# A change to a kernel

A Trainium2 kernel in raw Bass for eight cores. Each change is traced through the code before it is run; then its result is given, and at the end why.

## The inputs

From the reference program:

~~~python
kernel_name = 'mk_recurrent_d1_jaxref_2048_8c30a0'
def setup_inputs(seed: int = 0):
    np.random.seed(seed)
    _w = jnp.asarray
    def _L0_attn_setup():
        import jax, jax.numpy as jnp
        import numpy as np
        B, S, H, D = (2, 4096, 16, 128)
        HID = H * D
        C = 128
        EPS = 1e-06
        key = jax.random.key(seed)
        ks = jax.random.split(key, 9)
        sc = 0.02
        w = lambda k: jax.random.normal(k, (HID, HID), jnp.float32) * sc
        return {'x': jax.random.normal(ks[0], (B, S, HID), jnp.float32), 'Wq': w(ks[1]), 'bq': jnp.zeros((HID,), jnp.float32), 'Wk': w(ks[2]), 'bk': jnp.zeros((HID,), jnp.float32), 'Wv': w(ks[3]), 'bv': jnp.zeros((HID,), jnp.float32), 'Wo': w(ks[4]), 'bo': jnp.zeros((HID,), jnp.float32)}
    _L0_attn_in = _L0_attn_setup()
    def _L0_ffn_setup():
        import jax, jax.numpy as jnp
        import numpy as np
        EPS = 1e-05
        key = jax.random.key(seed)
        k1, k2 = jax.random.split(key)
        B, S, D_IN, D_OUT = (8, 2048, 2048, 2048)
        x = jax.random.normal(k1, (B, S, D_IN), dtype=jnp.float32)
        W = jax.random.normal(k2, (D_IN, D_OUT), dtype=jnp.float32)
        ln_w = jnp.ones((D_IN,), dtype=jnp.float32)
        ln_b = jnp.zeros((D_IN,), dtype=jnp.float32)
        return {'x': x, 'W': W, 'ln_w': ln_w, 'ln_b': ln_b}
    _L0_ffn_in = _L0_ffn_setup()
    _d = {
        "L0_attn_x": _L0_attn_in["x"],
        "L0_attn_Wq": _L0_attn_in["Wq"],
        "L0_attn_bq": _L0_attn_in["bq"],
        "L0_attn_Wk": _L0_attn_in["Wk"],
        "L0_attn_bk": _L0_attn_in["bk"],
        "L0_attn_Wv": _L0_attn_in["Wv"],
        "L0_attn_bv": _L0_attn_in["bv"],
        "L0_attn_Wo": _L0_attn_in["Wo"],
        "L0_attn_bo": _L0_attn_in["bo"],
        "L0_ffn_W": _L0_ffn_in["W"],
        "L0_ffn_ln_w": _L0_ffn_in["ln_w"],
        "L0_ffn_ln_b": _L0_ffn_in["ln_b"],
    }
    _x0 = _d["L0_attn_x"]
    _d["L0_attn_x"] = jax.random.normal(jax.random.fold_in(jax.random.key(seed), 1), (8, 4096, 2048), dtype=_x0.dtype)
    del _x0
    return _d
~~~

## The kernel

This version passes the check below. Parts that the changes do not touch are left out, as marked.

~~~python
import numpy as np
import ml_dtypes
from contextlib import ExitStack
import concourse.bass as bass
import concourse.mybir as mybir
from concourse.bass_utils import run_bass_kernel_spmd
F32 = mybir.dt.float32
BF16 = mybir.dt.bfloat16
AF = mybir.ActivationFunctionType
ALU = mybir.AluOpType
AX = mybir.AxisListType.X
S = 4096
D = 2048
H = 16
T = 1024
NP = S // T
NT = D // 128
MT = T // 128
EPS_LN = 1e-5
EPS_AT = 1e-6
N_CORES = 8
NG = 160
QK0 = 32
FO0 = 96
NCHUNK = 20
LAST_SLOT = 69
NB = 3
VP = 258
VM = H // 2 * VP
HC = 129
SCALE_SLOT = 18
def tern_slot(hb):
    return 21 + 2 * hb
TERN_AT = {tern_slot(hb): hb for hb in range(32)}
C_AT = {tern_slot(8 * n + 7) + 2: n for n in range(4)}
B_AT = {tern_slot(8 * n + 7) + 3: n for n in range(4)}
def abs_step(a):
    return 16 + 2 * a if a < 8 else QK0 + 2 * (a - 8) + 1
ABS_AT = {abs_step(a): a for a in range(16)}
def ln_step(p, m):
    if p == 0:
        return 122 + 4 * m
    return 5 + 6 * m if m < 4 else 108 + 12 * (m - 4)
LN_AT = [{ln_step(p, m): (p + 1) * MT + m for m in range(MT)} if p + 1 < NP else {}
         for p in range(NP)]
def x_step(p, m):
    return ln_step(p, m) - (5 if p == 0 or m < 4 else 6 if m == 4 else 10)
X_AT = [{x_step(p, m): (p + 1) * MT + m for m in range(MT)} if p + 1 < NP else {}
        for p in range(NP)]
def of_fo(i):
    n, m = divmod(i - FO0, 16)
    return n, m % 8, m >= 8
def turn_of_banks():
    turn = []
    for g in range(NP * NG):
        turn.append(("g", g))
        t = g - QK0
        if t == SCALE_SLOT:
            turn.append(("scale", 0))
        if t in C_AT:
            turn.append(("c", C_AT[t]))
        if t in B_AT:
            turn.append(("b", B_AT[t]))
    return turn
TURN = turn_of_banks()
PLACE = {what: k for k, what in enumerate(TURN)}
def v_ones_col(h):
    return h // 2 * VP + h % 2 * 129
def unit(p, h, s):
    return (p * H + h) * 2 + s
def slot_units(t):
    hh, r = divmod(t - 1, 4)
    def head(h, s):
        return (h, s) if 0 <= h < H else None
    if r == 0:
        return head(hh - 2, 1), head(hh - 1, 0), None
    if r == 1:
        return None, None, head(hh - 1, 0)
    if r == 2:
        return head(hh - 1, 0), head(hh - 1, 1), None
    return None, None, head(hh - 1, 1)
def build_nc():
    nc = bass.Bass("TRN2", target_bir_lowering=False, dynamic_dma_scratch_size=8192)
    x_in = nc.dram_tensor("x", [S, D], F32, kind="ExternalInput")
    y_out = nc.dram_tensor("y", [S, D], F32, kind="ExternalOutput")
    wv_in = nc.dram_tensor("w_v", [4, 128, 8192], F32, kind="ExternalInput")
    wqk_in = nc.dram_tensor("w_qk", [8, 128, 8192], F32, kind="ExternalInput")
    wo_in = nc.dram_tensor("w_o", [4, 128, 8192], F32, kind="ExternalInput")
    wf_in = nc.dram_tensor("w_f", [4, 128, 8192], F32, kind="ExternalInput")
    bq_in = nc.dram_tensor("b_q", [128, NT], F32, kind="ExternalInput")
    bk_in = nc.dram_tensor("b_k", [128, NT], F32, kind="ExternalInput")
    bv_in = nc.dram_tensor("b_v", [128, D], F32, kind="ExternalInput")
    bo_in = nc.dram_tensor("b_o", [128, D], F32, kind="ExternalInput")
    lnw_in = nc.dram_tensor("lnw", [128, NT], F32, kind="ExternalInput")
    lnb_in = nc.dram_tensor("lnb", [128, NT], F32, kind="ExternalInput")
    identb_in = nc.dram_tensor("identb", [128, 128], BF16, kind="ExternalInput")
    maskb_in = nc.dram_tensor("maskb", [128, 128], BF16, kind="ExternalInput")
    wscf = nc.dram_tensor("wscf", [4, 128, 8192], BF16, kind="Internal")
    with ExitStack() as ctx:
        e_ = ctx.enter_context
        def sb(name, shape, dt, cx=None):
            return (cx or ctx).enter_context(nc.sbuf_tensor(name, shape, dt))
# ... lines 103 to 131 left out
        with ExitStack() as cx:
# ... lines 133 to 143 left out
            with ExitStack() as cy:
                xln = [sb(f"xln{i}", [128, D], F32, cy) for i in range(2)]
                xn = [sb(f"xn{i}", [128, D], BF16, cy) for i in range(2)]
                big = [sb(f"big{i}", [128, MT * VM], BF16, cy) for i in range(2)]
                with ExitStack() as cz:
# ... lines 149 to 154 left out
        pj = [e_(nc.psum_tensor(f"pj{i}", [128, 512], F32)) for i in range(NB)]
        px = [e_(nc.psum_tensor(f"px{i}", [128, 512], F32)) for i in range(2)]
        pa = e_(nc.psum_tensor("pa", [128, 512], F32))
        po = e_(nc.psum_tensor("po", [128, 512], F32))
        pz = e_(nc.psum_tensor("pz", [128, 512], F32))
        pxt = [t.ap().bitcast(BF16) for t in px]
        ptr = pxt + [t.ap().bitcast(BF16) for t in (pa, po)]
        def sem(name):
            return e_(nc.semaphore(name))
# ... lines 164 to 166 left out
        s_x = [sem(f"x{i}") for i in range(4)]
        s_xt = [sem(f"xt{i}") for i in range(2)]
        s_xr = [sem(f"xr{i}") for i in range(4)]
        s_ys = [sem(f"ys{i}") for i in range(4)]
# ... lines 171 to 176 left out
        s_scl = sem("scl")
        s_tr = sem("tr")
        s_cmm = sem("cmm")
        s_bmm = sem("bmm")
# ... lines 181 to 187 left out
        s_wp = sem("wp")
        s_xc = sem("xc")
        s_c3 = sem("c3")
        s_cb = sem("cb")
# ... lines 192 to 207 left out
        s_bn = sem("bn")
        s_xn = sem("xn")
        s_ter = sem("ter")
        s_wsum = sem("wsum")
        s_thr = sem("thr")
        INI_ALL = 5 * 16
        def xbuf(p):
            return big[(2 * p) % 3]
        def vbuf(p):
            return big[(2 * p + 1) % 3]
        def outs(p, h, s):
            return bass.AP(vbuf(p), s * 4 * VM + h * 128,
                           [[MT * VM, 128], [VM, 4], [1, 128]])
        def kv_out(u, j):
            if j < 3:
                return px[u % 2][:, j * HC:(j + 1) * HC]
            return pz[:, u % 2 * HC:(u % 2 + 1) * HC]
        def o_out(j):
            if j < 3:
                return po[:, j * HC:(j + 1) * HC]
            return pz[:, 2 * HC:3 * HC]
        def blocks(ap):
            return ap.rearrange("p (j c) -> p j c", c=128)
        block = e_(nc.Block())
        @block.sync
        def _(sync):
            def load_first(m):
                if m >= 4:
                    sync.wait_ge(s_xn, m - 3)
                sync.dma_start(out=xfirst[m % 4][:, :],
                               in_=x_in[m * 128:(m + 1) * 128, :]
                               ).then_inc(s_x[m % 4], 16)
            def load_x(g):
                p, m = divmod(g, MT)
                if m == (0 if p == 1 else 4):
                    sync.wait_ge(s_nrm, p * 32)
                    for b in range(4):
                        sync.wait_ge(s_ot[b], 16 * 8 * p)
                sync.wait_ge(s_xn, g - 1)
                sync.dma_start(out=xln[g % 2][:, :],
                               in_=x_in[g * 128:(g + 1) * 128, :]
                               ).then_inc(s_x[g % 2], 16)
            def transpose_x(g):
                p, m = divmod(g, MT)
                if m == 0:
                    sync.wait_ge(s_mm, (p - 1) * NG)
                sync.wait_ge(s_xn, g + 1)
                sync.dma_start_transpose(
                    out=xbuf(p)[:, 0:NT * T].rearrange(
                        "p (i t) -> p i t", t=T)[:, :, m * 128:(m + 1) * 128],
                    in_=xn[g % 2][:, :]).then_inc(s_xt[g % 2], 16)
            def load_bias(p, e):
                k = p * 8 + e
                if 2 <= e < 6:
                    sync.wait_ge(s_vev, p * 32 + (e - 1) * 8)
                elif e >= 6:
                    sync.wait_ge(s_oev, p * 32 + (e - 5) * 8)
                elif p > 0:
                    sync.wait_ge(s_oev, (p - 1) * 32 + (e + 3) * 8)
                src = (bv_in, bo_in)[e // 4]
                n = e % 4
                sync.dma_start(
                    out=brow[k % 2][:, :],
                    in_=src[:, n * 512:(n + 1) * 512]
                    ).then_inc(s_br[k % 2], 16)
            def transpose_k(u, p, h, s):
                sync.wait_ge(s_kq, p * 64 + h * 4 + 2 + s + 1)
                if u >= 4:
                    sync.wait_ge(s_kv, u - 3)
                sync.dma_start_transpose(out=blocks(ktok[u % 4][:, :]),
                                         in_=kh[h % 2][:, s * 512:(s + 1) * 512]
                                         ).then_inc(s_kt[u % 4], 16)
            def transpose_out(u, p, h, s):
                sync.wait_ge(s_nrm, u + 1)
                sync.dma_start_transpose(out=outs(p, h, s), in_=otok[u % 4][:, :]
                                         ).then_inc(s_ot[u % 4], 16)
            def load_piece(k):
                n, q = divmod(k % 16, 4)
                if k < 2:
                    sync.wait_ge(s_xn, MT)
                elif k < 18:
                    sync.wait_ge(s_abs, k - 1)
                else:
                    sync.wait_ge(s_wst[k % 2], 16 * ((k - 16) // 2))
                sync.dma_start(out=stg[k % 2][:, :],
                               in_=wf_in[n, :, q * D:(q + 1) * D]
                               ).then_inc(s_stg[k % 2], 16)
            def store_piece(b):
                n, q = divmod(b, 4)
                sync.wait_ge(s_wp, 2 * b + 2)
                sync.dma_start(out=wscf[n, :, q * D:(q + 1) * D],
                               in_=wpr[b % 2][:, 0:D]
                               ).then_inc(s_wst[b % 2], 16)
            def ternary(i):
                t = i - QK0
                if i == 13:
                    sync.wait_ge(s_mm, 12)
                    load_piece(0)
                    load_piece(1)
                if i - 1 in ABS_AT:
                    load_piece(ABS_AT[i - 1] + 2)
                if t - 1 in TERN_AT and TERN_AT[t - 1] % 2 == 1:
                    store_piece(TERN_AT[t - 1] // 2)
                if t - 2 in TERN_AT and TERN_AT[t - 2] % 2 == 1:
                    b = TERN_AT[t - 2] // 2
                    if b < 14:
                        load_piece(b + 18)
            load_first(0)
            load_first(1)
            load_bias(0, 0)
            sync.wait_ge(s_w[0][1], 16)
            load_first(2)
            sync.wait_ge(s_w[0][2], 16)
            load_first(3)
            load_bias(0, 1)
            for m in range(4, MT):
                load_first(m)
            for p in range(NP):
                for i in range(NG):
                    if QK0 <= i <= QK0 + LAST_SLOT:
                        t = i - QK0
                        z = slot_units(t)[0]
                        if z:
                            transpose_out(unit(p, *z), p, *z)
                        if i < FO0 and t % 4 >= 2:
                            transpose_k(unit(p, t // 4, t % 2), p, t // 4, t % 2)
                    if p == 0:
                        ternary(i)
                    if i in (8, 16, 24, 32):
                        load_bias(p, i // 8 + 1)
                    if i in X_AT[p]:
                        load_x(X_AT[p][i])
                    if i - 2 in LN_AT[p] and p > 0:
                        transpose_x(LN_AT[p][i - 2])
                    if i < FO0:
                        continue
                    n, m, o = of_fo(i)
                    if o and m == 7:
                        if n < 2:
                            load_bias(p, 6 + n)
                        elif p + 1 < NP:
                            load_bias(p + 1, n - 2)
        @block.gpsimd
        def _(gpsimd):
            def load_chunk(c):
                p, ci = divmod(c, NCHUNK)
                sl = c % 3
                if c >= 3:
                    gpsimd.wait_ge(s_mm, 8 * (c - 2))
                if ci < 4:
                    src = wv_in[ci, :, :]
                elif ci < 12:
                    src = wqk_in[ci - 4, :, :]
                elif ci % 2 == 0:
                    n = (ci - 12) // 2
                    src = wscf[n, :, :]
                    if p == 0:
                        gpsimd.wait_ge(s_wst[0], 16 * (2 * n + 2))
                        gpsimd.wait_ge(s_wst[1], 16 * (2 * n + 2))
                else:
                    src = wo_in[(ci - 12) // 2, :, :]
                for j in range(4):
                    gpsimd.dma_start(out=ring[sl][:, j * D:(j + 1) * D],
                                     in_=src[:, j * D:(j + 1) * D]
                                     ).then_inc(s_w[sl][j], 16)
            def store_y(k):
                pn, m = divmod(k, 8)
                p, n = divmod(pn, 4)
                g = p * MT + m
                gpsimd.wait_ge(s_yd, k + 1)
                gpsimd.dma_start(
                    out=y_out[g * 128:(g + 1) * 128, n * 512:(n + 1) * 512],
                    in_=xy[k % 4][:, :]).then_inc(s_ys[k % 4], 16)
# ... lines 381 to 385 left out
            for p in range(NP):
                for i in range(NG):
                    c = p * NCHUNK + (i + 1) // 8 + 2
                    if i % 8 == 7 and c < NP * NCHUNK:
                        load_chunk(c)
                    k = p * NG + i - 1
                    if k > FO0 and (k % NG == NG - 1 or i - 1 >= FO0):
                        n, m, o = of_fo(k % NG)
                        if o:
# ... lines 395 to 399 left out
        def _(scalar):
            chain = 0
            def chained(i):
                nonlocal chain
                chain += 1
                i.then_inc(s_aseq, 1)
                scalar.wait_ge(s_aseq, chain)
            def ln_rs(g):
                i = g % 2
                p, m = divmod(g, MT)
                r2c = (p % 2) * MT + m
                scalar.wait_ge(s_bn, g + 1)
                chained(scalar.activation(lst[i][:, 0:1], mv[i][:, 1:2], AF.Ln,
                                          bias=eps_ln[:, :]))
                scalar.activation(lst[i][:, 1:2], lst[i][:, 0:1], AF.Exp, scale=-0.5
                                  ).then_inc(s_r, 1)
                chained(scalar.activation(lst[i][:, 2:3], lst[i][:, 0:1], AF.Exp,
                                          scale=-1.0))
                chained(scalar.activation(lst[i][:, 3:4], mv[i][:, 1:2], AF.Ln,
                                          bias=eps_ln[:, :], scale=lst[i][:, 2:3]))
                scalar.activation(r2[:, r2c:r2c + 1], lst[i][:, 3:4], AF.Exp,
                                  scale=-0.5).then_inc(s_r2, 1)
            def evict_qk(p, t):
                h, r = divmod(t, 4)
                j = p * 64 + t
                b = (bq, bk)[r // 2]
                scalar.wait_ge(s_mm, p * NG + QK0 + t + 1)
                bank = pj[PLACE["g", p * NG + QK0 + t] % NB]
                if j >= 2:
                    scalar.wait_ge(s_kq, j - 1)
                if p > 0 and t < 2:
                    scalar.wait_ge(s_yd, p * 32)
                scalar.activation(ee[j % 2][:, :], bank[:, :], AF.Exp,
                                  bias=b[:, h:h + 1])
                scalar.activation(er[j % 2][:, :], bank[:, :], AF.Relu,
                                  bias=b[:, h:h + 1]).then_inc(s_evq, 1)
            def state_first(u, h):
                if u % 2 == 1:
                    scalar.wait_ge(s_st, u)
                elif u >= 32:
                    scalar.wait_ge(s_st, u - 30)
                if u >= 2:
                    scalar.wait_ge(s_out, u - 1)
                scalar.copy(kvb[u % 2][:, 0:HC], state[:, h * HC:(h + 1) * HC]
                            ).then_inc(s_s0, 1)
            def state_rest(u):
                scalar.wait_ge(s_ch, u + 1)
                scalar.copy(kvb[u % 2][:, HC:4 * HC], ch[:, :]).then_inc(s_s13, 1)
            def attention(p, t):
                _, a, kv = slot_units(t)
                if a:
                    state_first(unit(p, *a), a[0])
                if kv:
                    state_rest(unit(p, *kv))
            def silu(p, n, m):
                j = (p * 4 + n) * 8 + m
                scalar.wait_ge(s_fev, j + 1)
                if j >= 8:
                    scalar.wait_ge(s_yd, j - 7)
                scalar.activation(sg[m][:, :], tf[j % 2][:, :], AF.Silu
                                  ).then_inc(s_silu, 1)
            def abs_piece(a):
                scalar.wait_ge(s_stg[a % 2], 16 * (a // 2 + 1))
                scalar.activation(stg[a % 2][:, :], stg[a % 2][:, :], AF.Abs,
                                  accum_out=wstat[:, a:a + 1]).then_inc(s_abs, 1)
            def weigh_piece(hb):
                b = hb // 2
                scalar.wait_ge(s_ter, hb + 1)
                for i in range(2):
                    c0 = (hb % 2) * 1024 + i * 512
                    k = (2 * hb + i) % 16
                    last = scalar.activation(
                        wpr[b % 2][:, c0:c0 + 512],
                        tern[b % 4][:, c0:c0 + 512], AF.Copy, scale=lnw[:, k:k + 1])
                last.then_inc(s_wp, 1)
            def ternary(i):
                t = i - QK0
                if i in ABS_AT:
                    abs_piece(ABS_AT[i])
                if t - 1 in TERN_AT:
                    weigh_piece(TERN_AT[t - 1])
                if t in C_AT:
                    n = C_AT[t]
                    scalar.wait_ge(s_cmm, n + 1)
                    if n > 0:
                        scalar.wait_ge(s_bmm, n)
                    scalar.copy(c3[0:3, :], pj[PLACE["c", n] % NB][0:3, :]
                                ).then_inc(s_c3, 1)
                if t in B_AT:
                    n = B_AT[t]
                    scalar.wait_ge(s_bmm, n + 1)
                    scalar.copy(c_b[:, n * 512:(n + 1) * 512],
                                pj[PLACE["b", n] % NB][:, :]).then_inc(s_cb, 1)
            def load_xr(p, n, m):
                k = (p * 4 + n) * 8 + m
                if k >= 4:
                    scalar.wait_ge(s_ys[k % 4], 16 * (k // 4))
                g = p * MT + m
                scalar.dma_start(out=xy[k % 4][:, :],
                               in_=x_in[g * 128:(g + 1) * 128, n * 512:(n + 1) * 512]
                               ).then_inc(s_xr[k % 4], 16)
            def copy_x(m):
                p = m // MT
                for half in range(2):
                    scalar.wait_ge(s_tr, 2 * m + half + 1)
                    last = scalar.copy(
                        xbuf(p)[:, 0:NT * T].rearrange("p (i t) -> p i t", t=T)[
                            :, half * 8:half * 8 + 8,
                            m % MT * 128:(m % MT + 1) * 128],
                        blocks(ptr[(2 * m + half) % 4][:, :]))
                last.then_inc(s_xc, 1)
            scalar.dma_start(out=identb[:, :], in_=identb_in[:, :]).then_inc(s_id, 16)
            scalar.dma_start(out=maskb[:, :], in_=maskb_in[:, :]).then_inc(s_ini, 16)
            scalar.dma_start(out=bq[:, :], in_=bq_in[:, :]).then_inc(s_ini, 16)
            scalar.dma_start(out=bk[:, :], in_=bk_in[:, :]).then_inc(s_ini, 16)
            scalar.dma_start(out=lnw[:, :], in_=lnw_in[:, :]).then_inc(s_ini, 16)
            scalar.dma_start(out=lnb[:, :], in_=lnb_in[:, :]).then_inc(s_ini, 16)
            scalar.wait_ge(s_vini, 1)
            scalar.activation(first_ln[:, :], eps_ln[:, :], AF.Ln)
            ln_rs(0)
            for m in range(MT):
                copy_x(m)
                if m <= 2:
                    ln_rs(m + 1)
                if 2 <= m < MT - 2:
                    ln_rs(m + 2)
            scalar.wait_ge(s_ini, INI_ALL)
            for p in range(NP):
                for i in range(NG):
                    t = i - QK0
                    if QK0 <= i < FO0:
                        evict_qk(p, t)
                    if 0 <= t <= LAST_SLOT:
                        attention(p, t)
                    if i >= FO0:
                        n, m, o = of_fo(i)
                        if not o:
                            silu(p, n, m)
                    if p == 0:
                        ternary(i)
                    if i in LN_AT[p]:
                        ln_rs(LN_AT[p][i])
                    if i - 3 in LN_AT[p] and p == 0:
                        copy_x(LN_AT[p][i - 3])
                    if i >= FO0:
                        if not o and m < 4:
                            load_xr(p, n, m)
                        if o and 2 <= m < 6:
                            load_xr(p, n, m + 2)
        @block.vector
        def _(vector):
            chain = 0
            def chained(i):
                nonlocal chain
                chain += 1
                i.then_inc(s_vseq, 1)
                vector.wait_ge(s_vseq, chain)
            def ln_stats(g):
                i = g % 2
                if g < MT:
                    xs = xfirst[g % 4]
                    vector.wait_ge(s_x[g % 4], 16 * (g // 4 + 1))
                else:
                    xs = xln[i]
                    vector.wait_ge(s_x[i], 16 * (2 + (g - MT) // 2 + 1))
                for j in range(4):
                    last = vector.bn_stats(bst[i][:, j * 6:(j + 1) * 6],
                                           xs[:, j * 512:(j + 1) * 512])
                chained(last)
                if g >= 2:
                    vector.wait_ge(s_r2, g - 1)
                vector.bn_aggr(mv[i][:, :], bst[i][:, :]).then_inc(s_bn, 1)
            def ln_apply(g):
                i = g % 2
                xs = xfirst[g % 4] if g < MT else xln[i]
                vector.wait_ge(s_r, g + 1)
                if g == MT:
                    vector.wait_ge(s_cb, 4)
                if 2 <= g < 2 * MT + 2:
                    vector.wait_ge(s_tr, 2 * (g - 1))
                elif g >= 2 * MT + 2:
                    vector.wait_ge(s_xt[i], 16 * ((g - 2 * MT) // 2))
                vector.tensor_scalar(xn[i][:, :], xs[:, :], mv[i][:, 0:1],
                                     lst[i][:, 1:2], ALU.subtract, ALU.mult
                                     ).then_inc(s_xn, 1)
            def evict_v(p, n, m):
                k = p * 8 + n
                vector.wait_ge(s_mm, p * NG + n * 8 + m + 1)
                if m == 0:
                    vector.wait_ge(s_br[k % 2], 16 * (k // 2 + 1))
                dst = bass.AP(vbuf(p), m * VM + n * 2 * VP,
                              [[MT * VM, 128], [VP, 2], [130, 2], [1, 128]])
                def heads(ap):
                    return ap.rearrange("p (a b c) -> p a b c", b=2, c=128)
                vector.tensor_tensor(dst, heads(pj[PLACE["g", p * NG + n * 8 + m] % NB][:, :]),
                                     heads(brow[k % 2][:, :]), ALU.add).then_inc(s_vev, 1)
            def ones_v(p):
                vector.wait_ge(s_mm, p * NG + 1)
                vector.memset(bass.AP(vbuf(p), 128,
                                      [[MT * VM, 128], [VM, MT], [VP, H // 2], [1, 2]]), 1.0)
            def finish_qk(p, t):
                h, r = divmod(t, 4)
                s = r % 2
                u = unit(p, h, s)
                j = p * 64 + t
                dst = (qh, kh)[r // 2][h % 2]
                vector.wait_ge(s_evq, j + 1)
                if u >= 4:
                    vector.wait_ge(s_out if r < 2 else s_kv, u - 3)
                vector.scalar_tensor_tensor(
                    dst[:, s * 512:(s + 1) * 512], ee[j % 2][:, :], 1.0,
                    er[j % 2][:, :], ALU.min, ALU.add).then_inc(s_kq, 1)
            def mask(u):
                vector.wait_ge(s_a, u + 1)
                if u >= 2:
                    vector.wait_ge(s_out, u - 1)
                vector.tensor_tensor(
                    blocks(am[u % 2][:, :]), blocks(pa[:, :]),
                    maskb[:, :].unsqueeze(1).broadcast_to([128, 4, 128]),
                    ALU.mult).then_inc(s_am, 1)
# ... lines 620 to 634 left out
            def normalise(u, h):
                zc, vc = (128, 0) if h % 2 == 0 else (0, 1)
                first = po[:, 0:3 * HC].rearrange("p (j c) -> p j c", c=HC)
                z, r = zi[0], zi[1]
# ... lines 639 to 645 left out
                vector.tensor_tensor(
                    blocks(otok[u % 4][:, 0:384]), first[:, :, vc:vc + 128],
                    r[:, 0:3].unsqueeze(2).broadcast_to([128, 3, 128]), ALU.mult)
                vector.tensor_scalar(otok[u % 4][:, 384:512], o_out(3)[:, vc:vc + 128],
                                     r[:, 3:4], None, ALU.mult).then_inc(s_nrm, 1)
            def attention(p, t):
                z, a, kv = slot_units(t)
                if z:
                    normalise(unit(p, *z), z[0])
                if a:
                    mask(unit(p, *a))
                if kv:
                    states(unit(p, *kv), kv[0])
            def split_lnb():
                part = lnb3[:, :].rearrange("p (i c) -> p i c", c=3)
                rest = [lnr[:, 0:NT], lnr[:, NT:2 * NT]]
                chained(vector.tensor_copy(part[:, :, 0], lnb[:, :]))
                chained(vector.tensor_tensor(rest[0], lnb[:, :], part[:, :, 0],
                                             ALU.subtract))
                chained(vector.tensor_copy(part[:, :, 1], rest[0]))
                chained(vector.tensor_tensor(rest[1], rest[0], part[:, :, 1],
                                             ALU.subtract))
                vector.tensor_copy(part[:, :, 2], rest[1]).then_inc(s_lnb, 1)
            def threshold():
                vector.wait_ge(s_abs, 16)
                vector.reduce_sum(wsum[:, :], wstat[:, :], axis=AX).then_inc(s_wsum, 1)
            def threshold_out():
                tot = pj[PLACE["scale", 0] % NB]
                vector.wait_ge(s_scl, 1)
                vector.tensor_scalar(thr[:, 0:1], tot[:, 0:1], 0.5 / (D * D), None,
                                     ALU.mult)
                vector.tensor_scalar(thr[:, 1:2], tot[:, 0:1], -0.5 / (D * D), None,
                                     ALU.mult).then_inc(s_thr, 1)
            def ternary(hb):
                b = hb // 2
                k = 16 + b
                c0 = (hb % 2) * 1024
                t = tern[b % 4][:, c0:c0 + 1024]
                w = stg[k % 2][:, c0:c0 + 1024]
                vector.wait_ge(s_stg[k % 2], 16 * (k // 2 + 1))
                vector.wait_ge(s_thr, 1)
                if b >= 4:
                    vector.wait_ge(s_cmm, b // 4)
                    vector.wait_ge(s_wp, hb - 7)
                chained(vector.tensor_scalar(t, w, thr[:, 1:2], None, ALU.is_lt))
                vector.scalar_tensor_tensor(t, w, thr[:, 0:1], t, ALU.is_gt,
                                            ALU.subtract).then_inc(s_ter, 1)
            def evict_f(p, n, m):
# ... lines 694 to 696 left out
                if j >= 2:
                    vector.wait_ge(s_silu, j - 1)
                if p == 0 and m == 0:
                    vector.wait_ge(s_cb, n + 1)
                if n == 0 and m == 0:
                    vector.wait_ge(s_r2, (p + 1) * MT)
                r2c = (p % 2) * MT + m
# ... lines 704 to 715 left out
                    vector.wait_ge(s_yd, j - 1)
                vector.tensor_tensor(to[j % 2][:, :],
                                     pj[PLACE["g", p * NG + i] % NB][:, :],
                                     brow[k % 2][:, :], ALU.add).then_inc(s_oev, 1)
                vector.wait_ge(s_oev, j + 1)
                vector.wait_ge(s_silu, j + 1)
                chained(vector.tensor_tensor(to[j % 2][:, :], to[j % 2][:, :],
                                             sg[m][:, :], ALU.mult))
                vector.wait_ge(s_xr[j % 4], 16 * (j // 4 + 1))
                vector.tensor_tensor(xy[j % 4][:, :], to[j % 2][:, :], xy[j % 4][:, :],
                                     ALU.add).then_inc(s_yd, 1)
            vector.memset(eps_ln[:, :], EPS_LN)
            vector.memset(ones_b[:, :], 1.0)
            vector.memset(ones_f[:, :], 1.0)
            vector.memset(state[:, :], 0.0).then_inc(s_vini, 1)
            ln_stats(0)
            ln_apply(0)
            ln_stats(1)
            ln_apply(1)
            ln_stats(2)
            ln_apply(2)
            ln_stats(3)
            for p in range(NP):
                for i in range(NG):
                    t = i - QK0
                    if p == 0 and i + 4 < MT:
                        ln_stats(i + 4)
                    if p == 0 and i + 3 < MT:
                        ln_apply(i + 3)
                    if p == 0 and i == QK0:
                        vector.wait_ge(s_ini, INI_ALL)
                        split_lnb()
                    if i == 0:
                        ones_v(p)
                    if i < QK0:
                        evict_v(p, i // 8, i % 8)
                    if t == 0 and 0 < p < NP - 1:
                        for b in range(2):
                            vector.wait_ge(s_xt[b], 16 * ((p - 1) * 4 + 2))
                    if 0 <= t <= LAST_SLOT:
                        attention(p, t)
                    if QK0 <= i < FO0:
                        finish_qk(p, t)
                    if i >= FO0:
                        n, m, o = of_fo(i)
                        if o:
                            evict_o(p, n, m)
                        else:
                            evict_f(p, n, m)
                    if p == 0:
                        if t == SCALE_SLOT - 1:
                            threshold()
                        if t == SCALE_SLOT:
                            threshold_out()
                        if t in TERN_AT:
                            ternary(TERN_AT[t])
                    if i in LN_AT[p]:
                        ln_stats(LN_AT[p][i])
                    if i - 1 in LN_AT[p]:
                        ln_apply(LN_AT[p][i - 1])
        @block.tensor
        def _(tensor):
            def take_bank(what):
                k = PLACE[what]
                if k >= NB:
                    kind, n = TURN[k - NB]
                    if kind == "scale":
                        tensor.wait_ge(s_thr, 1)
                    elif kind == "c":
                        tensor.wait_ge(s_c3, n + 1)
                    elif kind == "b":
                        tensor.wait_ge(s_cb, n + 1)
                    else:
                        p, i = divmod(n, NG)
                        if i < QK0:
                            tensor.wait_ge(s_vev, p * 32 + i + 1)
                        elif i < FO0:
                            tensor.wait_ge(s_evq, p * 64 + i - QK0 + 1)
                        elif (i - FO0) % 16 < 8:
                            tensor.wait_ge(
                                s_fev, p * 32 + (i - FO0) // 16 * 8 + i % 8 + 1)
                        else:
                            tensor.wait_ge(
                                s_oev, p * 32 + (i - FO0) // 16 * 8 + i % 8 + 1)
                return pj[k % NB]
            def wait_chunk(c, j):
                tensor.wait_ge(s_w[c % 3][j], 16 * (c // 3 + 1))
            def rows(p, i, c, src, m):
                bank = take_bank(("g", p * NG + i))
                for k in range(NT):
                    if p == 0 and i + 1 < MT and k == (8 if i == 0 else 4):
                        transpose_x(i + 1)
                    if i % 8 == 0 and k % 4 == 0:
                        wait_chunk(c, k // 4)
                    last = tensor.matmul(
                        bank[:, :], src(k, m), ring[c % 3][:, k * 512:(k + 1) * 512],
                        start=(k == 0), stop=(k == NT - 1))
                last.then_inc(s_mm, 1)
            def columns(p, h, r, c):
                bank = take_bank(("g", p * NG + QK0 + h * 4 + r))
                x = xbuf(p)
                base = (r // 2) * 4096 + (h % 2) * 128
                tok = (r % 2) * 512
                for k in range(NT):
                    if h % 2 == 0 and r % 2 == 0 and k % 8 == 0:
                        wait_chunk(c, r + k // 8)
                    last = tensor.matmul(
                        bank[:, :],
                        ring[c % 3][:, base + k * 256:base + k * 256 + 128],
                        x[:, k * T + tok:k * T + tok + 512],
                        start=(k == 0), stop=(k == NT - 1))
                last.then_inc(s_mm, 1)
            def scores(u, p, h, s):
                q, k = qh[h % 2], kh[h % 2]
                tensor.wait_ge(s_kq, p * 64 + h * 4 + 2 + s + 1)
                if u > 0:
                    tensor.wait_ge(s_am, u)
                for j in range(4):
                    c0 = s * 512 + j * 128
                    last = tensor.matmul(pa[:, j * 128:(j + 1) * 128],
                                         k[:, c0:c0 + 128], q[:, c0:c0 + 128],
                                         start=True, stop=True)
                last.then_inc(s_a, 1)
# ... lines 839 to 861 left out
                                  kvb[u % 2][:, j * HC:(j + 1) * HC],
                                  start=True, stop=False)
                    last = tensor.matmul(o_out(j), am[u % 2][:, j * 128:(j + 1) * 128],
                                         vbuf(p)[:, v0:v0 + HC],
                                         start=False, stop=True)
                last.then_inc(s_out, 1)
            def attention(p, t):
                z, a, kv = slot_units(t)
                if z:
                    outputs(unit(p, *z), p, *z)
                if a:
                    scores(unit(p, *a), p, *a)
                if kv:
                    outer(unit(p, *kv), p, *kv)
            def ternary(t):
                if t == SCALE_SLOT:
                    bank = take_bank(("scale", 0))
                    tensor.wait_ge(s_wsum, 1)
                    tensor.matmul(bank[:, 0:1], ones_f[:, :], wsum[:, :],
                                  start=True, stop=True).then_inc(s_scl, 1)
                if t in C_AT:
                    n = C_AT[t]
                    bank = take_bank(("c", n))
                    tensor.wait_ge(s_ter, 8 * n + 8)
                    tensor.wait_ge(s_lnb, 1)
                    for k in range(NT):
                        c0 = (k % 4) * 512
                        last = tensor.matmul(bank[0:3, :], lnb3[:, k * 3:(k + 1) * 3],
                                             tern[k // 4][:, c0:c0 + 512],
                                             start=(k == 0), stop=(k == NT - 1))
                    last.then_inc(s_cmm, 1)
                if t in B_AT:
                    n = B_AT[t]
                    bank = take_bank(("b", n))
                    tensor.wait_ge(s_c3, n + 1)
                    tensor.matmul(bank[:, :], ones_f[0:3, :], c3[0:3, :],
                                  start=True, stop=True).then_inc(s_bmm, 1)
            def transpose_x(m):
                tensor.wait_ge(s_xn, m + 1)
                if m >= 2:
                    tensor.wait_ge(s_xc, m - 1)
                for half in range(2):
                    bank = ptr[(2 * m + half) % 4]
                    for k in range(8):
                        c0 = (half * 8 + k) * 128
                        last = tensor.transpose(bank[:, k * 128:(k + 1) * 128],
                                                xn[m % 2][:, c0:c0 + 128],
                                                identb[:, :])
                    last.then_inc(s_tr, 1)
            tensor.wait_ge(s_vini, 1)
            tensor.wait_ge(s_id, 16)
            transpose_x(0)
            for p in range(NP):
                def xtile(k, m):
                    c0 = k * T + m * 128
                    return xbuf(p)[:, c0:c0 + 128]
                def otile(k, m):
                    c0 = m * VM + k * 128
                    return vbuf(p)[:, c0:c0 + 128]
                for i in range(NG):
                    t = i - QK0
                    c = p * NCHUNK + i // 8
                    if i < MT:
                        if p == 0:
                            tensor.wait_ge(s_xc, i + 1)
                        elif p == 1:
                            tensor.wait_ge(s_xc, MT + i + 1)
                        else:
                            g = (p - 2) * MT + i
                            tensor.wait_ge(s_xt[g % 2], 16 * (g // 2 + 1))
                    if i == QK0 + 4:
                        tensor.wait_ge(s_vev, (p + 1) * 32)
                    if i == FO0 + 8:
                        tensor.wait_ge(s_ot[0], 16 * 8 * (p + 1))
                        tensor.wait_ge(s_ot[2], 16 * 8 * (p + 1))
                    if i == FO0 + 12:
                        tensor.wait_ge(s_ot[1], 16 * 8 * (p + 1))
                        tensor.wait_ge(s_ot[3], 16 * 8 * (p + 1))
                    if i < QK0:
                        rows(p, i, c, xtile, i % 8)
                    elif i < FO0:
                        columns(p, t // 4, t % 4, c)
                    elif of_fo(i)[2]:
                        rows(p, i, c, otile, i % 8)
                    else:
                        rows(p, i, c, xtile, i % 8)
                    if 0 <= t <= LAST_SLOT:
                        attention(p, t)
                    if p == 0:
                        ternary(t)
                        if i - 3 in LN_AT[p]:
                            transpose_x(LN_AT[p][i - 3])
    return nc
_NC_CACHE = {}
def _get_nc():
    if "nc" not in _NC_CACHE:
        _NC_CACHE["nc"] = build_nc()
    return _NC_CACHE["nc"]
def kernel(L0_attn_x, L0_attn_Wq, L0_attn_bq, L0_attn_Wk, L0_attn_bk,
           L0_attn_Wv, L0_attn_bv, L0_attn_Wo, L0_attn_bo,
           L0_ffn_W, L0_ffn_ln_w, L0_ffn_ln_b):
    nc = _get_nc()
    x = np.ascontiguousarray(np.asarray(L0_attn_x, dtype=np.float32))
    def colmajor16(v):
        return np.ascontiguousarray(
            np.asarray(v, dtype=np.float32).reshape(NT, 128).T)
    def tiles(w, width):
        w = np.asarray(w, dtype=np.float32).reshape(NT, 128, D // width, width)
        return np.ascontiguousarray(w.transpose(2, 1, 0, 3)).reshape(
            D // width, 128, NT * width)
    def row(v):
        return np.ascontiguousarray(np.tile(
            np.asarray(v, dtype=np.float32).reshape(1, D), (128, 1)))
    common = {
        "w_v": tiles(L0_attn_Wv, 512),
        "w_qk": np.ascontiguousarray(np.concatenate(
            [tiles(L0_attn_Wq, 256), tiles(L0_attn_Wk, 256)], axis=2)),
        "w_o": tiles(L0_attn_Wo, 512),
        "w_f": tiles(L0_ffn_W, 512),
        "b_q": colmajor16(L0_attn_bq),
        "b_k": colmajor16(L0_attn_bk),
        "b_v": row(L0_attn_bv),
        "b_o": row(L0_attn_bo),
        "lnw": colmajor16(L0_ffn_ln_w),
        "lnb": colmajor16(L0_ffn_ln_b),
        "identb": np.eye(128, dtype=ml_dtypes.bfloat16),
        "maskb": np.triu(np.ones((128, 128), dtype=ml_dtypes.bfloat16)),
    }
    in_maps = []
    for b in range(N_CORES):
# ... lines 992 to 998 left out
~~~

## The check

Each version is built for the chip and then run in the instruction-level simulator with its race detector on. The run must end, and the outputs must be finite and agree with the reference within bounds. A version can fail by a data race, a semaphore race, a deadlock, NaN or inf, wrong values, a read of memory that it has not written, or a refusal by the build. The simulator fills memory that was never written with NaN and refuses most reads of bytes that still belong to an earlier tile. The race detector takes semaphore waits and drains, with what follows from them, as order. Queue order serves between TensorE's matmuls and transposes, except in the row-tile case below; on another engine it does not order a compute instruction's write after an earlier compute instruction's read, whatever the distance. It also counts as data races, when nothing orders them, two engines on one PSUM bank and 32-partition quadrant, reads included; two matmuls from different row tiles of one tiling mode into one bank and quadrant; and two Pool instructions in which different Q7 cores both read or both write the same 16 partitions, the cores being counted from each operand's start partition. A wait on an engine's compute instruction covers its earlier compute instructions. Most reads of SBUF or PSUM bytes last written under another tensor's name are refused, padding included.

## Change 1, to the kernel above

~~~diff
--- before.py
+++ after.py
@@ -43,6 +43,13 @@
     return 5 + 6 * m if m < 4 else 108 + 12 * (m - 4)
 LN_AT = [{ln_step(p, m): (p + 1) * MT + m for m in range(MT)} if p + 1 < NP else {}
          for p in range(NP)]
+def by_dma(g):
+    return g >= 2 * MT and g % MT < 4
+def nth(g):
+    if g < 2 * MT:
+        return g
+    p, m = divmod(g, MT)
+    return (p - 2) * 4 + m if m < 4 else 2 * MT + (p - 2) * 4 + m - 4
 def x_step(p, m):
     return ln_step(p, m) - (5 if p == 0 or m < 4 else 6 if m == 4 else 10)
 X_AT = [{x_step(p, m): (p + 1) * MT + m for m in range(MT)} if p + 1 < NP else {}
@@ -255,7 +262,7 @@
                 sync.dma_start_transpose(
                     out=xbuf(p)[:, 0:NT * T].rearrange(
                         "p (i t) -> p i t", t=T)[:, :, m * 128:(m + 1) * 128],
-                    in_=xn[g % 2][:, :]).then_inc(s_xt[g % 2], 16)
+                    in_=xn[g % 2][:, :]).then_inc(s_xt[nth(g) % 2], 16)
             def load_bias(p, e):
                 k = p * 8 + e
                 if 2 <= e < 6:
@@ -337,7 +344,7 @@
                         load_bias(p, i // 8 + 1)
                     if i in X_AT[p]:
                         load_x(X_AT[p][i])
-                    if i - 2 in LN_AT[p] and p > 0:
+                    if i - 2 in LN_AT[p] and by_dma(LN_AT[p][i - 2]):
                         transpose_x(LN_AT[p][i - 2])
                     if i < FO0:
                         continue
@@ -500,13 +507,14 @@
                                ).then_inc(s_xr[k % 4], 16)
             def copy_x(m):
                 p = m // MT
+                q = nth(m)
                 for half in range(2):
-                    scalar.wait_ge(s_tr, 2 * m + half + 1)
+                    scalar.wait_ge(s_tr, 2 * q + half + 1)
                     last = scalar.copy(
                         xbuf(p)[:, 0:NT * T].rearrange("p (i t) -> p i t", t=T)[
                             :, half * 8:half * 8 + 8,
                             m % MT * 128:(m % MT + 1) * 128],
-                        blocks(ptr[(2 * m + half) % 4][:, :]))
+                        blocks(ptr[(2 * q + half) % 4][:, :]))
                 last.then_inc(s_xc, 1)
             scalar.dma_start(out=identb[:, :], in_=identb_in[:, :]).then_inc(s_id, 16)
             scalar.dma_start(out=maskb[:, :], in_=maskb_in[:, :]).then_inc(s_ini, 16)
@@ -539,7 +547,7 @@
                         ternary(i)
                     if i in LN_AT[p]:
                         ln_rs(LN_AT[p][i])
-                    if i - 3 in LN_AT[p] and p == 0:
+                    if i - 3 in LN_AT[p] and not by_dma(LN_AT[p][i - 3]):
                         copy_x(LN_AT[p][i - 3])
                     if i >= FO0:
                         if not o and m < 4:
@@ -575,10 +583,12 @@
                 vector.wait_ge(s_r, g + 1)
                 if g == MT:
                     vector.wait_ge(s_cb, 4)
-                if 2 <= g < 2 * MT + 2:
-                    vector.wait_ge(s_tr, 2 * (g - 1))
-                elif g >= 2 * MT + 2:
-                    vector.wait_ge(s_xt[i], 16 * ((g - 2 * MT) // 2))
+                if g >= 2:
+                    k = nth(g - 2)
+                    if by_dma(g - 2):
+                        vector.wait_ge(s_xt[k % 2], 16 * (k // 2 + 1))
+                    else:
+                        vector.wait_ge(s_tr, 2 * (k + 1))
                 vector.tensor_scalar(xn[i][:, :], xs[:, :], mv[i][:, 0:1],
                                      lst[i][:, 1:2], ALU.subtract, ALU.mult
                                      ).then_inc(s_xn, 1)
@@ -751,7 +761,7 @@
                         evict_v(p, i // 8, i % 8)
                     if t == 0 and 0 < p < NP - 1:
                         for b in range(2):
-                            vector.wait_ge(s_xt[b], 16 * ((p - 1) * 4 + 2))
+                            vector.wait_ge(s_xt[b], 16 * 2 * p)
                     if 0 <= t <= LAST_SLOT:
                         attention(p, t)
                     if QK0 <= i < FO0:
@@ -897,11 +907,12 @@
                     tensor.matmul(bank[:, :], ones_f[0:3, :], c3[0:3, :],
                                   start=True, stop=True).then_inc(s_bmm, 1)
             def transpose_x(m):
+                q = nth(m)
                 tensor.wait_ge(s_xn, m + 1)
-                if m >= 2:
-                    tensor.wait_ge(s_xc, m - 1)
+                if q >= 2:
+                    tensor.wait_ge(s_xc, q - 1)
                 for half in range(2):
-                    bank = ptr[(2 * m + half) % 4]
+                    bank = ptr[(2 * q + half) % 4]
                     for k in range(8):
                         c0 = (half * 8 + k) * 128
                         last = tensor.transpose(bank[:, k * 128:(k + 1) * 128],
@@ -924,11 +935,12 @@
                     if i < MT:
                         if p == 0:
                             tensor.wait_ge(s_xc, i + 1)
-                        elif p == 1:
-                            tensor.wait_ge(s_xc, MT + i + 1)
                         else:
-                            g = (p - 2) * MT + i
-                            tensor.wait_ge(s_xt[g % 2], 16 * (g // 2 + 1))
+                            k = nth(p * MT + i)
+                            if by_dma(p * MT + i):
+                                tensor.wait_ge(s_xt[k % 2], 16 * (k // 2 + 1))
+                            else:
+                                tensor.wait_ge(s_xc, k + 1)
                     if i == QK0 + 4:
                         tensor.wait_ge(s_vev, (p + 1) * 32)
                     if i == FO0 + 8:
@@ -949,8 +961,8 @@
                         attention(p, t)
                     if p == 0:
                         ternary(t)
-                        if i - 3 in LN_AT[p]:
-                            transpose_x(LN_AT[p][i - 3])
+                    if i - 3 in LN_AT[p] and not by_dma(LN_AT[p][i - 3]):
+                        transpose_x(LN_AT[p][i - 3])
     return nc
 _NC_CACHE = {}
 def _get_nc():
~~~

### Trace

1. The hunks in order.
- `by_dma(g)` and `nth(g)` are new index helpers.
- SP `transpose_x` increments `s_xt[nth(g) % 2]`.
- SP issues it only where `by_dma` holds.
- ACT `copy_x` takes its `s_tr` count and its `ptr` bank from `q = nth(m)`.
- ACT calls it wherever `by_dma` is false.
- `ln_apply` waits on `s_xt` or `s_tr` before writing `xn`.
- The DVE wait at `t == 0` becomes `16 * 2 * p`.
- TensorE `transpose_x` uses `q` for its bank and its `s_xc` wait.
- TensorE's first eight rows wait on `s_xt` or `s_xc`.
- The TensorE call leaves the `p == 0` guard.

2. Helper values.
- `g` 0..15 gives `nth = g`, all through TensorE.
- `g` 16..19 gives 0..3 and 24..27 gives 4..7, both by DMA.
- `g` 20..23 gives 16..19 and 28..31 gives 20..23, through TensorE.

The TensorE sequence is therefore 0..23 without a gap and the DMA sequence is 0..7. The three callers agree. For p = 1, SP issues at i = 7, 13, 19, 25, while TensorE and ACT act at 111, 123, 135, 147. For p = 3 `LN_AT` is empty.

3. Counts of `s_tr` and `s_xc`. Each TensorE transpose raises `s_tr` by two. `copy_x(20)` has q = 16 and waits for 33 and 34, exactly that tile's two halves. The last, g = 31, has q = 23 and waits for 47 and 48. `s_xc` ends at 24. In phase 2, row i = 4 waits `s_xc >= 17` and i = 7 waits for 20. In phase 3 these are 21 and 24. Phase 1 waits for 9..16, as before. Each count names the right copy.

4. Counts of `s_xt`. DMA k = 0, 2, 4, 6 raise `s_xt[0]` to 16, 32, 48, 64, and the odd ones raise `s_xt[1]` likewise. Can two DMAs in flight share one semaphore and fill each other's count? The Trainium skill's page on DMA warns of that. DMA k = 2 (g = 18) waits `s_xn >= 19`, and `ln_apply(18)` waited `s_xt[0] >= 16`. DMA k = 4 (g = 24) follows `ln_apply(20)`, which waited for 32. DMA k = 6 (g = 26) follows `ln_apply(26)`, which waited for 48. The odd side repeats this through g = 19, 21, 27. At most one is open per semaphore.

5. Overwriting `xn[g % 2]`.
- `ln_apply(16)` waits `s_tr >= 30`, for tile 14.
- `ln_apply(18)` waits `s_xt[0] >= 16`.
- `ln_apply(20)` waits `s_xt[0] >= 32`, for tile 18.
- `ln_apply(22)` waits `s_tr >= 34`, for q = 16.
- `ln_apply(24)` waits 38 and `ln_apply(25)` waits 40, for tiles 22 and 23.
- `ln_apply(28)` waits `s_xt[0] >= 64`.
- `ln_apply(30)` waits `s_tr >= 42`.

In every case the previous reader of that slot is the one waited for.

6. The wait at `t == 0`. Its likely purpose is that attention buffers share bytes with `xn`; those declarations are left out. For p = 1 it asks 32, which is k = 2 and 3, tiles 18 and 19. For p = 2 it asks 64, tiles 26 and 27. These are all the DMA readers issued by i = 25. The old 96 at p = 2 would exceed the new total of 64; the new value is reachable. Tiles 22, 23, 30 and 31 are now read by TensorE, and phase 2 or 3 evictions wait on a later `s_mm`, which covers those transposes.

7. PSUM banks. q = 16 takes `ptr[0]`, `ptr[1]` (px), q = 17 takes pa and po. Could attention of phase 1 still be reading them at i = 111? The last slot is 69, i = 101, where `slot_units(69)` gives only z = (15, 1). TensorE waits at i = 104 and 108 for every `s_ot` at `16 * 8 * (p + 1)`. Each such DMA waited on `s_nrm`, so all normalising of the phase is finished, with the earlier DVE `mask` and `states` instructions. ACT's `state_rest` reads `ch`, which is not among the PSUM tensors. Between transposes, q waits `s_xc >= q - 1`, so copy q - 2, which used the same pair, is done. When attention starts in phase 2, TensorE has already waited `s_xc >= 20` at i = 7, so no ACT read remains. The bodies of `outer` and `outputs` are partly left out.

8. Does a transpose disturb accumulation? The Trainium skill's PSUM page says a 2-byte transpose clears its bank's written bits and overwrites. No group is open in px, pa or po at steps 111 to 147, since these steps accumulate only in `pj`, whose banks are separate. The output is eight 128-column bf16 blocks, 2048 bytes, one bank.

9. ACT's new writes to `xbuf`. In phase 1 `xbuf(2)` is `big[1]`, formerly `vbuf(0)`. The copies follow `s_tr >= 33`, and this transpose is later in TensorE order than every phase 0 read; DMA writes to `vbuf(0)` were waited for by TensorE at phase 0 steps 104 and 108. In phase 2 `xbuf(3)` is `big[0]`, formerly `vbuf(1)`, by the same chain. SP's own m = 0 wait on `s_mm` (160, 320) stays. DMA and ACT fill token columns 0..511 and 512..1023 of each block, disjoint. Later `evict_v(3)` writes `big[1]` after `s_mm >= 481`, and TensorE had consumed both `s_xc` and `s_xt` by phase 2 row 7.

10. Is `identb` still intact in phases 1 and 2? Its declaration is left out. Phase 0 already reads it at i = 125 to 153, after attention and while the output-stage buffers are in use, and `copy_x` fills `xbuf(1)` from 125. The buffers in printed code used in phases 1 and 2 had all been used before its last phase 0 read, so no printed line overwrites it later.

11. Deadlock. At i = 123, DVE has applied g = 21 at i = 121, TensorE transposes after its row, and ACT copies. At i = 135, not an output row, ACT first runs `silu`, needing `evict_f(135)`, which needs TensorE's row 135, issued before the transpose. At i = 147 `load_xr` for m = 3 follows the copy; its consumer comes eight steps later. At 123 `load_xr` serves m = 5, while `evict_o` there is at m = 3. `load_x(21)` at i = 110 needs `s_xn >= 20`, met at step 24. `ln_apply(24)` in phase 2 needs `s_tr` 38, made at 135 of phase 1. No cycle appears.

12. Weighing. No fault was found in counts, banks or buffers. The riskiest new access is TensorE's transpose into px, pa and po in phases 1 and 2, closed by `tensor.wait_ge(s_ot[...], 16 * 8 * (p + 1))` before it and by `tensor.wait_ge(s_xc, k + 1)` after it. What remains is the left-out declarations and bodies. The forecast is a pass.

Verdict before the run: it passes the check (chance of passing: 90 in 100).

### Result

The version passed the check. It also gave the right result on a Trainium2 chip.

## Why change 1 passed

A near version deadlocked:

~~~text
DeadlockException: Deadlock detected!
simulate(): machine quiescent with 5 timeline(s) still parked — deadlock:
  Core 0: DVE is stuck at I-7789 (EventSemaphore, just after kernel.py:604): xt0 (Sem118) is 64 and must be >= 96. Everything found on this core that adds to it has run; SP I-576 (DmaTransposeAnt, kernel.py:262) is the last in program order.
  Core 0: ACT is stuck at I-3228 (EventSemaphore, just before kernel.py:439): kq (Sem165) is 128 and must be >= 129. DVE I-7793 (TensorScalarPtr, kernel.py:619) would add 1, but comes 4 instructions after I-7789, where DVE is stuck; 127 more instructions would add to it.
[cut]
~~~

From that version to this one:

~~~diff
--- before.py
+++ after.py
@@ -762,5 +762,5 @@
                     if t == 0 and 0 < p < NP - 1:
                         for b in range(2):
-                            vector.wait_ge(s_xt[b], 16 * ((p - 1) * 4 + 2))
+                            vector.wait_ge(s_xt[b], 16 * 2 * p)
                     if 0 <= t <= LAST_SLOT:
                         attention(p, t)
~~~

The easiest place to break was the DVE wait at `t == 0`. Previously every tile transposed during phases 1 and 2 (tiles 16 to 31) raised `s_xt`, so the old formula, `16 * ((p - 1) * 4 + 2)`, asked 32 at p = 1 and 96 at p = 2. Now `by_dma` keeps four tiles per phase on the DMA, and `nth(g) % 2` splits them two and two. Each semaphore thus reaches 32 by p = 1 and 64 by p = 2, its final value.

The near version kept the old formula. DVE parked with `xt0` at 64, needing 96, and every adder had run. ACT then waited for `kq` 129, the wait of `evict_qk` at p = 2, t = 2 (j = 130), whose adder comes after the parked DVE wait. The new `16 * 2 * p` asks 32 and 64, which cover tiles 18, 19 and 26, 27. The rule, that a wait must not exceed what its adders can supply, is visible in the code and in the message.

The remaining counts agree too. TensorE tiles number 0 to 23, so `s_tr` ends at 48 and `s_xc` at 24. `ln_apply` waits for the reader of tile g - 2 on whichever path it took. In phases 1 and 2, transposes into px, pa and po start at step 111, after the `s_ot` waits at 104 and 108. The version also gave the right result on the chip.

The trace in hindsight. The forecast was right. Step 6 decided it: it recounted the requests as 32 and 64 and noted that "The old 96 at p = 2 would exceed the new total of 64", which is the near version's deadlock. Step 6's reason for the wait, `xn` sharing bytes with attention buffers, is a guess about left-out declarations. Step 7 rests partly on the left-out bodies of `outer`, `outputs` and `states`, and step 10 on the left-out declaration of `identb`. The pass settles these doubts for the simulator's check, and the chip run gave the right result.

To carry over. When some increments of a semaphore are moved to another path, recompute every wait on it, including a stand-alone wait far from the moved code, and compare its largest request with the new total.
